# A change to a kernel

A Trainium2 kernel in raw Bass. Each change is traced through the code before it is run; then its result is given, and at the end why.

## The inputs

From the reference program:

~~~python
kernel_name = 'mk_flamingo_gated_d1_seqx_r2_96e7a1'
_drawn_inputs = setup_inputs
def setup_inputs(seed: int=0):
    np.random.seed(seed)
    _w = jnp.asarray
    def _rec_inputs():
        import jax
        import jax.numpy as jnp
        _rk = jax.random.key(seed)
        x = -7.109e-05 + 0.9999 * jax.random.normal(jax.random.fold_in(_rk, 1), (4, 1024, 2048), jnp.float32)
        _lenS = 1024 - jax.random.randint(jax.random.fold_in(_rk, 7), (4,), 0, max(1, 1024 // 4) + 1, jnp.int32)
        _lenS2 = 64 - jax.random.randint(jax.random.fold_in(_rk, 8), (4,), 0, max(1, 64 // 4) + 1, jnp.int32)
        _ctx_4096P = jax.random.normal(jax.random.fold_in(_rk, 11), (4, 16, 2048), jnp.float32)
        _ctx_4096c = jax.random.dirichlet(jax.random.fold_in(_rk, 511), 0.3 * jnp.ones((16,), jnp.float32), (4, 64))
        _ctx_4096t = jnp.einsum('bsk,bkd->bsd', _ctx_4096c, _ctx_4096P)
        _ctx_4096t = _ctx_4096t * jax.lax.rsqrt(jnp.mean(jnp.square(_ctx_4096t)) + 1e-12) * 0.953939
        ctx_4096 = -0.00010331 + 0.999899 * (_ctx_4096t + 0.3 * jax.random.normal(jax.random.fold_in(_rk, 611), (4, 64, 2048), jnp.float32))
        _g = jax.random.normal(jax.random.fold_in(_rk, 9001), (2, 1), jnp.float32)
        _g = jnp.sign(_g) * jnp.maximum(jnp.abs(_g), 1.0) + (_g == 0) * 1.0
        g_xattn = _g[0]
        g_ffn = _g[1]
        return (x, ctx_4096, g_xattn, g_ffn)
    x, ctx_4096, g_xattn, g_ffn = _rec_inputs()
    def _L0_xattn_setup():
        import jax, jax.numpy as jnp
        import numpy as np
        key = jax.random.key(seed)
        k1, k2 = jax.random.split(key)
        B, Lq, Lk, D = (16, 512, 1024, 2048)
        query = jax.random.normal(k1, (B, Lq, D), dtype=jnp.float32)
        key_t = jax.random.normal(k2, (B, Lk, D), dtype=jnp.float32)
        return {'query': query, 'key': key_t}
    _L0_xattn_all = _L0_xattn_setup()
    _L0_xattn_in = {k: v for k, v in _L0_xattn_all.items() if k in ()}
    del _L0_xattn_all
    def _L0_ffn_setup():
        import jax, jax.numpy as jnp
        import numpy as np
        def binarize_weight(W):
            alpha = jnp.mean(jnp.abs(W), axis=tuple(range(1, W.ndim)), keepdims=True)
            return alpha * jnp.sign(W)
        key = jax.random.key(seed)
        k1, k2, k3 = jax.random.split(key, 3)
        B, S, D_IN, D_OUT = (4, 1024, 2048, 2048)
        x = jax.random.normal(k1, (B, S, D_IN), dtype=jnp.float32)
        weight_real = jax.random.normal(k2, (D_OUT, D_IN), dtype=jnp.float32)
        bias = jax.random.normal(k3, (D_OUT,), dtype=jnp.float32)
        return {'x': x, 'weight_real': weight_real, 'bias': bias}
    _L0_ffn_all = _L0_ffn_setup()
    _L0_ffn_in = {k: v for k, v in _L0_ffn_all.items() if k in ('weight_real', 'bias')}
    del _L0_ffn_all
    return {'x': x, 'ctx_4096': ctx_4096, 'g_xattn': g_xattn, 'g_ffn': g_ffn, 'L0_ffn_weight_real': _L0_ffn_in['weight_real'], 'L0_ffn_bias': _L0_ffn_in['bias']}
def setup_inputs(seed=0):
    import zlib
    import numpy as np
    out = dict(_drawn_inputs(seed))
    spreads = {}
    factors = {}
    for name, (base, spread) in spreads.items():
        noise = np.random.default_rng([zlib.crc32(name.encode()), seed]).standard_normal(out[name].shape)
        drawn = base * np.exp(spread * noise) if base else spread * noise
        out[name] = jnp.asarray(drawn.astype(out[name].dtype))
    for name, factor in factors.items():
        out[name] = (out[name] * factor).astype(out[name].dtype)
    return out
~~~

## The kernel

This version passes the check below. Parts that the changes do not touch are left out, as marked.

~~~python
import concourse.bass as bass
from concourse import mybir
from contextlib import ExitStack
P = 128
BANK = 512
GROUP = BANK // P
LN_SCALE = 2.0 ** 10
PROB_SCALE = 2.0 ** 14
KEY_TOP = 2.0 ** 14
EPS = 1e-5
def flamingo_gated_kernel(
    nc: bass.Bass,
# ... lines 13 to 19 left out
):
    F32, F16, I32 = mybir.dt.float32, mybir.dt.float16, mybir.dt.int32
# ... lines 22 to 24 left out
    NB, S, D = x.shape
    NKEY = ctx_keys.shape[1]
    DO = weight.shape[0]
    NT = NB * S // P
    ND = D // P
    NC = D // BANK
    NG = ND // GROUP
# ... lines 32 to 34 left out
    RX, RW, RB = 4, 4, 3
# ... lines 36 to 39 left out
    assert NKEY * 2 == P and D == DO and NC == 4 and NG == 4 and NB == 4
    assert TILES_PER_BATCH == 2 * STEPS and NT == FIRST + STEPS * LOOPS + 5
    x_t = x.rearrange("b (t p) d -> (b t) p d", p=P)
# ... lines 43 to 45 left out
    w_t = weight.rearrange("(t p) (a h n) -> t h p a n", p=P, a=4, h=2)
    SCORES_AT, PT_AT, C_AT, SPREAD_AT = 2, 4, {6: 0, 7: 1, 8: 2, 9: 3}, 8
    LATE_SCORES_AT, LATE_PT_AT, LATE_C_AT, LATE_SPREAD_AT = 9, 11, {12: 0, 13: 1, 14: 2, 15: 3}, 14
    LATE_FIRST_SPREAD_AT = 4
    PAIR_BLOCKS = 32
    PAIR_SPREAD = {3: 2, 15: 3}
# ... lines 52 to 62 stand in the diff
        def sb(name, shape, dt=F32):
            return ctx.enter_context(nc.sbuf_tensor(name, shape, dt))
        def psum(name, shape):
# ... lines 66 to 73 stand in the diff
        kt_cur = sb("kt_cur", [P, ND, P], F16)
        kd_cur = sb("kd_cur", [P, 2, D], F16)
        xr = sb("xr", [P, RX, D])
        x1t = sb("x1t", [P, 2, 2, D], F16)
        qt = sb("qt", [P, 2, D], F16)
        xs1 = sb("xs1", [P, D])
        xn1 = sb("xn1", [P, D])
        xn2 = sb("xn2", [P, D])
        xs2 = sb("xs2", [P, D])
        factors = sb("factors", [P, 2, 4])
        spread = sb("spread", [P, 2, 4])
        same_i = sb("same_i", [P, P])
# ... lines 86 to 92 stand in the diff
        ones = sb("ones", [P, P])
        alpha_in = sb("alpha_in", [P, GROUP, P])
        abs_sum = sb("abs_sum", [P, 2 * NW])
        logits = sb("logits", [P, NKEY])
        ex = sb("ex", [P, NKEY])
        prob = sb("prob", [P, 2, NKEY], F16)
        pt = sb("pt", [P, P], F16)
        st1 = sb("st1", [P, NC, 6])
        st2 = sb("st2", [P, NC, 6])
# ... lines 102 to 124 left out
        kscale = sb("kscale", [P, 1])
        lscale = sb("lscale", [P, 1])
        neg_lscale = sb("neg_lscale", [P, 1])
        gates = sb("gates", [P, 2])
        tanh_g = sb("tanh_g", [P, 2])
# ... lines 130 to 133 left out
        s_ps = psum("s_ps", [P, BANK])
        setup_ps = psum("setup_ps", [P, RB, BANK])
        pt_ps = s_ps[:, 2 * P:2 * P + P // 2].bitcast(F16)
        consts_in = sem("consts_in")
        bias_in = sem("bias_in")
        ctx_in = [sem(f"ctx_in{i}") for i in range(2)]
        x_in = [sem(f"x_in{s}") for s in range(RX)]
        out_done = [sem(f"out_done{s}") for s in range(RX)]
        w_in = [sem(f"w_in{s}") for s in range(RW)]
        kts_stored = [sem(f"kts_stored{i}") for i in range(2)]
        khl_stored = [sem(f"khl_stored{i}") for i in range(2)]
        kt_in = sem("kt_in")
        kd_in = sem("kd_in")
        xs1_in = sem("xs1_in")
        moved2 = sem("moved2")
        ones_set = sem("ones_set")
        ident_zero = sem("ident_zero")
        ident_set = sem("ident_set")
        ident16_set = sem("ident16_set")
# ... lines 153 to 157 left out
        kchain = sem("kchain")
        tanh_set = sem("tanh_set")
        gchain = sem("gchain")
        khl_high = sem("khl_high")
        khl_low = sem("khl_low")
        k_tr = sem("k_tr")
        k_high = sem("k_high")
        k_low = sem("k_low")
# ... lines 166 to 178 left out
        factors_set = sem("factors_set")
        spread_full = sem("spread_full")
        spread_set = sem("spread_set")
# ... lines 182 to 194 left out
        pt_full = sem("pt_full")
        pt_set = sem("pt_set")
# ... lines 197 to 214 left out
        def columns(row, h):
            return row.rearrange("p (a h n) -> p h a n", a=4, h=2)[:, h]
        def laid_out(slot, h):
            return xr[:, slot, D // 2 * h:D // 2 * (h + 1)].rearrange("p (a n) -> p a n", a=4)
# ... lines 219 to 221 left out
        def move_x1(queue, u):
            queue.wait_ge(xn2_set, u + 1)
            move_to_quadrants(queue, xs2, xn2, moved2)
        block = ctx.enter_context(nc.Block())
        @block.sync
        def _(sp):
            def load_quadrants(u):
                if not (isinstance(u, int) and u == 0):
                    sp.wait_ge(turned1, u)
# ... lines 231 to 244 stand in the diff
                    sp.wait_ge(w_tr, 2 * before + 2)
                    if before % 2 == 0:
                        sp.wait_ge(abs_dve, before // 2 + 1)
                    else:
                        sp.wait_ge(abs_act, before // 2 + 1)
# ... lines 250 to 274 stand in the diff
                    load_quadrants(2 if h == RW + 5 else 3)
            load_quadrants(4)
            def store(u, r):
                sp.wait_ge(y_added, 7 if isinstance(u, int) and u == 0 else u * NC + NC)
                sp.dma_start(out_t[u], xr[:, r, :]).then_inc(out_done[r], 16)
            def reload(u, r, times):
                sp.wait_ge(out_done[r], times * 16)
                sp.dma_start(xr[:, r, :], x_t[u + RX]).then_inc(x_in[r], 16)
            store(0, 0)
            reload(0, 0, 1)
            move_x1(sp, 3)
            store(1, 1)
# ... lines 287 to 294 stand in the diff
                    store(t - 1, (r - 1) % RX)
                    reload(t - 1, (r - 1) % RX, i + (FIRST + j - 1) // RX + 1)
                    load_quadrants(t + 3)
                    if j == 2:
                        batch = (i + 2) // 2
                        sp.wait_ge(scores_ready, i * STEPS + 2 * STEPS)
                        load_kt(batch)
                        sp.wait_ge(c_ready, i * STEPS * NC + 2 * STEPS * NC)
                        load_kd(batch)
                    move_x1(sp, t + 2)
            for t in range(FIRST + STEPS * LOOPS, NT):
                store(t - 1, (t - 1) % RX)
                if t + 3 < NT:
                    reload(t - 1, (t - 1) % RX, (t - 1) // RX + 1)
                    load_quadrants(t + 3)
                if t + 2 < NT:
                    move_x1(sp, t + 2)
            store(NT - 1, (NT - 1) % RX)
            for r in range(RX):
                sp.wait_ge(out_done[r], 16 * (NT // RX))
        @block.gpsimd
        def _(pool):
            nc.gpsimd.memset(ident[:, :], 0.0).then_inc(ident_zero, 1)
            pool.wait_ge(ident_zero, 1)
            nc.gpsimd.affine_select(out=ident[:, :], in_=ident[:, :], compare_op=ALU.not_equal, fill=1.0, base=0,
                                    pattern=[[-1, P]], channel_multiplier=1).then_inc(ident_set, 1)
# ... lines 321 to 324 left out
            def rstd(u, mv, ve, r, mr, nm, mv_set, ve_set, r_set, mr_set, nm_set):
# ... lines 326 to 330 left out
                nc.gpsimd.tensor_tensor(mr[:, :], mv[:, 0:1], r[:, :], ALU.mult).then_inc(mr_set, 1)
                pool.wait_ge(mr_set, u + 1)
                nc.gpsimd.tensor_tensor(nm[:, :], zero[:, :], mr[:, :], ALU.subtract).then_inc(nm_set, 1)
            def rstd1(u):
                rstd(u, mv1, ve1, r1, mr1, nm1, mv1_set, ve1_set, r1_set, mr1_set, nm1_set)
            def rstd2(u):
                rstd(u, mv2, ve2, r2, mr2, nm2, mv2_set, ve2_set, r2_set, mr2_set, nm2_set)
            def add_bias(u, r):
                pool.wait_ge(xn2_set, u + 1)
                nc.gpsimd.tensor_tensor(xr[:, r, :], xr[:, r, :], bias_b[:, :], ALU.add).then_inc(x1b_set, 1)
# ... lines 341 to 360 stand in the diff
            add_bias(2, 2)
            rstd2(3)
            add_bias(3, 3)
            rstd1(4)
            rstd1(5)
            rstd2(4)
            add_bias(4, 0)
            def step(t, r, attention=True, ln1=True):
                if ln1:
                    rstd1(t + 3)
                if attention:
                    rstd2(t + 2)
                    add_bias(t + 2, (r + 2) % RX)
# ... lines 374 to 379 left out
        def _(act):
            def normalise1(u):
                act.wait_ge(spread_full, u + 1)
                nc.scalar.copy(spread[:, :, :].rearrange("p a b -> p (a b)"), s_ps[:, 0:8]).then_inc(spread_set, 1)
                act.wait_ge(spread_set, u + 1)
                act.wait_ge(xs1_in, u * 64 + 64)
                for c in range(4):
                    last = nc.scalar.activation(xs1[:, chunk(c)], xs1[:, chunk(c)], ACT.Identity,
                                                bias=spread[:, 1, c:c + 1], scale=spread[:, 0, c:c + 1])
                last.then_inc(xs1_set, 1)
# ... lines 390 to 395 left out
            def high_q(u):
                act.wait_ge(turned1, u + 1)
                if not (isinstance(u, int) and u == 0):
                    act.wait_ge(scores_ready, u)
                nc.scalar.activation(qt[:, 0, :], xn1[:, :], ACT.Copy, scale=LN_SCALE).then_inc(q_high, 1)
            def high_x1(u, slot):
                act.wait_ge(turned2, u + 1)
                if not isinstance(u, int) or u >= 3:
                    act.wait_ge(y_ready, u * NC - NC)
                elif u == 2:
                    act.wait_ge(y_ready, 7)
                nc.scalar.activation(x1t[:, slot, 0, :], xn2[:, :], ACT.Copy, scale=LN_SCALE).then_inc(x1_high, 1)
            def exp(u):
                act.wait_ge(neg_max_set, u + 1)
                nc.scalar.activation(ex[:, :], logits[:, :], ACT.Exp, bias=neg_max[:, :], scale=lscale[:, :],
                                     accum_out=sum_ex[:, :]).then_inc(ex_set, 1)
            def copy_pt(u):
                if not (isinstance(u, int) and u == 0):
                    act.wait_ge(c_ready, u * NC)
                act.wait_ge(pt_full, u + 1)
                nc.scalar.copy(pt[:, :], pt_ps).then_inc(pt_set, 1)
            def sign_group(m):
                w, g = m // NG, m % NG
                act.wait_ge(w_tr, m + 1)
                nc.scalar.activation(wsign[:, GROUP * g:GROUP * (g + 1), P * w:P * (w + 1)],
                                     setup_ps[:, setup_order.index(("w", m)) % RB, :].rearrange("p (a b) -> p a b", a=GROUP),
                                     ACT.Sign).then_inc(w_signed, 1)
            def abs_half(h):
                act.wait_ge(w_in[h % RW], 16 * (h // RW + 1))
                act.wait_ge(w_tr, 2 * h + 2)
                nc.scalar.activation(wstage[:, h % RW, :], wstage[:, h % RW, :], ACT.Abs,
                                     accum_out=abs_sum[:, h:h + 1]).then_inc(abs_act, 1)
            def sign_tile(w):
                for m in range(NG * w, NG * (w + 1)):
                    sign_group(m)
                abs_half(2 * w + 1)
            def key_high(i, g):
                act.wait_ge(k_tr, NG * i + g + 1)
                src = setup_ps[:, setup_order.index(("keys", NG * i + g)) % RB, :].rearrange(
                    "p (a b k) -> p b a k", a=GROUP, b=2)
                for b in range(2):
# ... lines 437 to 474 stand in the diff
                    sign_group(CHUNK_GROUPS + 2 * k)
                    sign_group(CHUNK_GROUPS + 1 + 2 * k)
                    if k % 2 == 1:
                        abs_half(2 * (GROUP + k // 2) + 1)
                if k in PAIR_SPREAD:
                    normalise1(PAIR_SPREAD[k])
                if k in (6, 18):
                    high_q(2 if k == 6 else 3)
                if k in PAIR_SCORES:
                    exp(PAIR_SCORES[k])
                if k in PAIR_PT:
                    copy_pt(PAIR_PT[k])
# ... lines 487 to 492 left out
            normalise1(4)
# ... lines 494 to 518 left out
        def _(dve):
            def norm_stats1(u, r, n):
                if n == 0:
                    dve.wait_ge(x_in[r], (u - r) * (16 // RX) + 16)
                nc.vector.bn_stats(st1[:, n, :], xr[:, r, chunk(n)]).then_inc(stats1, 1)
            def stats1_done(u):
                dve.wait_ge(stats1, u * NC + NC)
            def norm_mean1(u):
                nc.vector.bn_aggr(mv1[:, :], st1[:, :, :].rearrange("p a b -> p (a b)")).then_inc(mv1_set, 1)
            def stats2_done(u):
                dve.wait_ge(stats2, u * NC + NC)
            def norm_mean2(u):
                nc.vector.bn_aggr(mv2[:, :], st2[:, :, :].rearrange("p a b -> p (a b)")).then_inc(mv2_set, 1)
            def ln1_mean(u, r):
                for n in range(NC):
                    norm_stats1(u, r, n)
                stats1_done(u)
                norm_mean1(u)
            def turn(dst, src):
                for h in range(2):
                    last = nc.vector.transpose(
# ... lines 540 to 542 left out
            def place_factors(u):
                dve.wait_ge(nm1_set, u + 1)
                nc.vector.tensor_scalar(factors[:, 0, :], own_c[:, :], r1[:, 0:1], None, ALU.mult)
                nc.vector.tensor_scalar(factors[:, 1, :], own_c[:, :], nm1[:, 0:1], None, ALU.mult).then_inc(factors_set, 1)
            def turn_q(u):
                dve.wait_ge(xs1_set, u + 1)
                turn(xn1, xs1).then_inc(turned1, 1)
            def turn_x1(u):
                dve.wait_ge(moved2, u * 64 + 64)
                turn(xn2, xs2).then_inc(turned2, 1)
            def low_q(u):
                dve.wait_ge(q_high, u + 1)
                nc.vector.scalar_tensor_tensor(out=qt[:, 1, :], in0=xn1[:, :], scalar=LN_SCALE, in1=qt[:, 0, :],
                                               op0=ALU.mult, op1=ALU.subtract).then_inc(q_set, 1)
            def low_x1(u, slot):
                dve.wait_ge(x1_high, u + 1)
                nc.vector.scalar_tensor_tensor(out=x1t[:, slot, 1, :], in0=xn2[:, :], scalar=LN_SCALE,
                                               in1=x1t[:, slot, 0, :], op0=ALU.mult, op1=ALU.subtract).then_inc(x1t_set, 1)
            def max_logits(u):
# ... lines 562 to 567 left out
                nc.vector.tensor_scalar(neg_max[:, :], row_max[:, :], neg_lscale[:, 0:1], None,
                                        ALU.mult).then_inc(neg_max_set, 1)
            def split_probs(u):
                dve.wait_ge(ex_set, u + 1)
                nc.vector.tensor_scalar(prob[:, 0, :], ex[:, :], PROB_SCALE, None, ALU.mult).then_inc(prob_high, 1)
                nc.vector.reciprocal(rec_ex[:, :], sum_ex[:, :]).then_inc(rec_set, 1)
                dve.wait_ge(prob_high, u + 1)
                nc.vector.scalar_tensor_tensor(out=prob[:, 1, :], in0=ex[:, :], scalar=PROB_SCALE, in1=prob[:, 0, :],
                                               op0=ALU.mult, op1=ALU.subtract).then_inc(prob_set, 1)
                dve.wait_ge(rec_set, u + 1)
                nc.vector.tensor_scalar(coef[:, :], rec_ex[:, :], gx[:, 0:1], None, ALU.mult).then_inc(coef_set, 1)
            def add_attention(u, r, n):
                dve.wait_ge(c_ready, u * NC + (n + 1))
                if n == 0:
                    dve.wait_ge(coef_set, u + 1)
                nc.vector.scalar_tensor_tensor(out=xr[:, r, chunk(n)], in0=c_ps[:, n % 2, :], scalar=coef[:, 0:1],
                                               in1=xr[:, r, chunk(n)], op0=ALU.mult, op1=ALU.add).then_inc(x1_set, 1)
            def norm_stats2(u, r, n):
                dve.wait_ge(x1_set, u * NC + (n + 1))
                nc.vector.bn_stats(st2[:, n, :], xr[:, r, chunk(n)]).then_inc(stats2, 1)
            def scale_y(t, n, r):
# ... lines 589 to 591 left out
                nc.vector.tensor_tensor(ytmp[:, bank, :], y_ps[:, bank, :], alpha_b[:, chunk(n)],
                                        ALU.mult).then_inc(y_scaled, 1)
# ... lines 594 to 603 left out
            def sum_abs(w):
                h = 2 * w
                dve.wait_ge(w_in[h % RW], 16 * (h // RW + 1))
                nc.vector.tensor_reduce(abs_sum[:, h:h + 1], wstage[:, h % RW, :], X, ALU.add,
                                        apply_absolute_value=True).then_inc(abs_dve, 1)
            def spread_alpha(w):
                dve.wait_ge(abs_dve, w + 1)
                dve.wait_ge(abs_act, w + 1)
                if w >= GROUP:
                    dve.wait_ge(alpha_tr, w // GROUP)
                nc.vector.tensor_scalar(alpha_in[:, w % GROUP, :], ones[:, :], abs_sum[:, 2 * w:2 * w + 1],
                                        abs_sum[:, 2 * w + 1:2 * w + 2], ALU.mult, ALU.add).then_inc(alpha_in_set, 1)
            def take_alpha(n):
                dve.wait_ge(alpha_tr, n + 1)
                nc.vector.tensor_scalar(alpha_b[:, chunk(n)], setup_ps[:, setup_order.index(("alpha", n)) % RB, :],
                                        gy[:, 0:1], None, ALU.mult).then_inc(alpha_set, 1)
            def key_low(i, g):
                dve.wait_ge(k_high, NG * i + g + 1)
                src = setup_ps[:, setup_order.index(("keys", NG * i + g)) % RB, :].rearrange(
                    "p (a b k) -> p b a k", a=GROUP, b=2)
                for b in range(2):
                    dst = kts[i][:, b, GROUP * g:GROUP * (g + 1), :]
# ... lines 626 to 647 stand in the diff
            dve.wait_ge(kchain, 1)
            nc.vector.tensor_scalar(kinv[:, :], kpow[:, :], 2.0 ** -90, 1.0 / KEY_TOP, ALU.max, ALU.mult).then_inc(kchain, 1)
            dve.wait_ge(kchain, 2)
            nc.vector.reciprocal(kscale[:, :], kinv[:, :]).then_inc(kchain, 1)
            dve.wait_ge(kchain, 3)
            nc.vector.tensor_scalar(lscale[:, :], kinv[:, :], 1.0 / LN_SCALE, None, ALU.mult).then_inc(kchain, 1)
            nc.vector.tensor_scalar(neg_lscale[:, :], kinv[:, :], -1.0 / LN_SCALE, None, ALU.mult).then_inc(kchain, 1)
            dve.wait_ge(tanh_set, 1)
            nc.vector.tensor_scalar(gx[:, :], tanh_g[:, 0:1], kinv[:, 0:1], 1.0 / PROB_SCALE, ALU.mult,
                                    ALU.mult).then_inc(gchain, 1)
# ... lines 658 to 712 stand in the diff
                    spread_alpha(GROUP + k // 2)
                if k in (1, 13):
                    u = 2 if k == 1 else 3
                    ln1_mean(u, u)
                if k in (2, 14):
                    place_factors(2 if k == 2 else 3)
                if k in (5, 17):
                    turn_q(2 if k == 5 else 3)
                if k in (6, 18):
                    low_q(2 if k == 6 else 3)
                if k in PAIR_SCORES:
                    max_logits(PAIR_SCORES[k])
                    split_probs(PAIR_SCORES[k])
                if k in PAIR_C:
                    u, n = PAIR_C[k]
                    add_attention(u, u, n)
                    norm_stats2(u, u, n)
# ... lines 730 to 737 stand in the diff
                    finish_y(k // 4 % 2, k // 8, k // 4 % 2)
                if k == 26:
                    turn_x1(2)
                if k == 28:
                    low_x1(2, 0)
            finish_y(1, 3, 1)
            ln1_mean(4, 0)
            finish_y(2, 0, 2)
            place_factors(4)
            turn_x1(3)
            turn_q(4)
            low_x1(3, 1)
            low_q(4)
            finish_y(2, 1, 2)
            ln1_mean(5, 1)
            place_factors(5)
# ... lines 754 to 756 left out
            for n in range(NC):
# ... lines 758 to 806 left out
        def _(pe):
            def through_bank(kind, src, done):
                n = setup_order.index(kind)
                if n >= RB:
                    what, m = setup_order[n - RB]
                    pe.wait_ge({"keys": k_low, "w": w_signed, "alpha": alpha_set}[what], m + 1)
                for b in range(GROUP):
                    last = nc.tensor.transpose(setup_ps[:, n % RB, P * b:P * (b + 1)], src(b), ident[:, :])
                last.then_inc(done, 1)
            def transpose_keys(i, g):
                if g == 0:
                    pe.wait_ge(ctx_in[i], 32)
                rows = xr[:, 2 + i, D // 2 * (g // 2):D // 2 * (g // 2 + 1)].rearrange("p (m k) -> p k m", k=8)
                through_bank(("keys", NG * i + g), lambda b: rows[:, GROUP * (g % 2) + b], k_tr)
            def transpose_w(m):
                h = m // 2
                if m % 2 == 0:
                    pe.wait_ge(w_in[h % RW], 16 * (h // RW + 1))
                rows = wstage[:, h % RW, :].rearrange("p (m k) -> p k m", k=8)
                through_bank(("w", m), lambda b: rows[:, GROUP * (m % 2) + b], w_tr)
            def transpose_alpha(n):
                pe.wait_ge(alpha_in_set, GROUP * (n + 1))
                through_bank(("alpha", n), lambda b: alpha_in[:, b, :], alpha_tr)
            def spread_factors(u):
                if isinstance(u, int) and u == 0:
                    pe.wait_ge(spreader_set, 5)
                pe.wait_ge(factors_set, u + 1)
                nc.tensor.matmul(s_ps[:, 0:8], same_i[:, :], factors[:, :, :].rearrange("p a b -> p (a b)"), start=True,
                                 stop=True).then_inc(spread_full, 1)
            def scores(u):
                pe.wait_ge(q_set, u + 1)
                for k in range(ND):
                    for part in range(2):
                        last = nc.tensor.matmul(s_ps[:, 0:P], qt[:, part, P * k:P * (k + 1)], kt_cur[:, k, :],
                                                start=(k == 0 and part == 0), stop=(k == ND - 1 and part == 1))
                last.then_inc(scores_ready, 1)
            def transpose_probs(u):
                pe.wait_ge(prob_set, u + 1)
                nc.tensor.transpose(pt_ps, prob[:, :, :].rearrange("p a b -> p (a b)"), ident16[:, :]).then_inc(pt_full, 1)
            def attend(u, n):
                if n == 0:
                    pe.wait_ge(pt_set, u + 1)
                if not (isinstance(u, int) and u == 0 and n < 2):
                    pe.wait_ge(x1_set, u * NC + (n - 1))
                for part in range(2):
                    last = nc.tensor.matmul(c_ps[:, n % 2, :], pt[:, :], kd_cur[:, part, chunk(n)],
                                            start=(part == 0), stop=(part == 1))
                last.then_inc(c_ready, 1)
            def ffn_block(bank, slot, n, q):
                for k in range(4 * q, 4 * q + 4):
                    for part in range(2):
                        last = nc.tensor.matmul(y_ps[:, bank, :], x1t[:, slot, part, P * k:P * (k + 1)],
                                                wsign[:, k, chunk(n)], start=(k == 0 and part == 0),
# ... lines 860 to 890 stand in the diff
                    if tile == 0:
                        pe.wait_ge(w_signed, CHUNK_GROUPS * (n + 1))
                    if n == 0:
                        pe.wait_ge(x1t_set, tile + 1)
                    if n > 0:
                        pe.wait_ge(y_scaled, 2 * n + tile - 1)
                ffn_block(tile, tile, n, q)
                if k < 24:
                    transpose_w(CHUNK_GROUPS + 2 * k)
                    transpose_w(CHUNK_GROUPS + 1 + 2 * k)
                if k in PAIR_ALPHA:
                    transpose_alpha(PAIR_ALPHA[k])
                if k in PAIR_SPREAD:
                    spread_factors(PAIR_SPREAD[k])
# ... lines 905 to 910 left out
            def step(t, r, attention=True, ln1=True, keys=None, late=False):
# ... lines 912 to 914 left out
                for k in range(BLOCKS):
                    n, q = k // 4, k % 4
                    if q == 0:
                        pe.wait_ge(y_scaled, t * NC + (n - 1))
                    ffn_block(n % 2, r % 2, n, q)
                    if late and k == LATE_FIRST_SPREAD_AT:
                        spread_factors(t + 2)
                    if ln1 and k == spread_at:
                        spread_factors(t + 3)
                    if attention:
                        if k == scores_at:
                            if keys is not None:
                                pe.wait_ge(kt_in, keys)
                            scores(t + 2)
                        if k == pt_at:
# ... lines 930 to 936 stand in the diff
                for j in range(STEPS):
                    step(i * STEPS + (FIRST + j), (FIRST + j) % RX, keys=i * 16 + 32 if j == 3 else None)
            for t in range(FIRST + STEPS * LOOPS, NT):
                step(t, t % RX, attention=t + 2 < NT, ln1=t + 3 < NT)
_INS = ['x', 'ctx_4096', 'g_xattn', 'g_ffn', 'L0_ffn_weight_real', 'L0_ffn_bias']
_OUTS = [((4, 1024, 2048), 'float32')]
def kernel(**inputs):
# ... lines 944 to 949 left out
    for name in _INS:
        a = _np.ascontiguousarray(inputs[name])
        arrays[f"in_{name}_dram"] = a
        args.append(nc.dram_tensor(f"in_{name}_dram", a.shape, _mybir.dt.from_np(a.dtype), kind="ExternalInput").ap())
# ... lines 954 to 960 left out
~~~

## The check

Each version is built for the chip and then run in the instruction-level simulator with its race detector on. The run must end, and the outputs must be finite and agree with the reference within bounds. A version can fail by a data race, a semaphore race, a deadlock, NaN or inf, wrong values, a read of memory that it has not written, or a refusal by the build. The simulator fills memory that was never written with NaN and refuses most reads of bytes that still belong to an earlier tile. The race detector takes semaphore waits and drains, with what follows from them, as order. Queue order serves between TensorE's matmuls and transposes, except in the row-tile case below; on another engine it does not order a compute instruction's write after an earlier compute instruction's read, whatever the distance. It also counts as data races, when nothing orders them, two engines on one PSUM bank and 32-partition quadrant, reads included; two matmuls from different row tiles of one tiling mode into one bank and quadrant; and two Pool instructions in which different Q7 cores both read or both write the same 16 partitions, the cores being counted from each operand's start partition. A wait on an engine's compute instruction covers its earlier compute instructions. Most reads of SBUF or PSUM bytes last written under another tensor's name are refused, padding included.

## Change 1, to the kernel above

~~~diff
--- before.py
+++ after.py
@@ -52,11 +52,15 @@
     PAIR_SCORES = {8: 2, 20: 3}
     PAIR_PT = {10: 2, 22: 3}
     PAIR_C = {11: (2, 0), 12: (2, 1), 13: (2, 2), 14: (2, 3), 23: (3, 0), 24: (3, 1), 25: (3, 2), 26: (3, 3)}
-    PAIR_ALPHA = {7: 1, 15: 2, 23: 3}
+    PAIR_ALPHA = {1: 0, 9: 1, 17: 2, 25: 3}
     CHUNK_GROUPS = NG * GROUP
-    setup_order = [("keys", n) for n in range(2 * NG)] + [("w", m) for m in range(CHUNK_GROUPS)] + [("alpha", 0)]
-    for n in range(1, NC):
-        setup_order += [("w", m) for m in range(CHUNK_GROUPS * n, CHUNK_GROUPS * (n + 1))] + [("alpha", n)]
+    setup_order = [("keys", n) for n in range(NG)] + [("w", m) for m in range(8)]
+    setup_order += [("keys", n) for n in range(NG, 2 * NG)] + [("w", m) for m in range(8, CHUNK_GROUPS)]
+    for k in range(PAIR_BLOCKS):
+        if k < 24:
+            setup_order += [("w", CHUNK_GROUPS + 2 * k), ("w", CHUNK_GROUPS + 2 * k + 1)]
+        if k in PAIR_ALPHA:
+            setup_order += [("alpha", PAIR_ALPHA[k])]
     def seq_y(t, n):
         return 2 * n + t if isinstance(t, int) and t < 2 else t * 4 + n
     with ExitStack() as ctx:
@@ -66,8 +70,8 @@
             return ctx.enter_context(nc.psum_tensor(name, shape, F32))
         def sem(name):
             return ctx.enter_context(nc.semaphore(name))
-        kt_dram = nc.dram_tensor("kt_dram", [NB, P, ND * P], F16, kind="Internal").ap()
-        kd_dram = nc.dram_tensor("kd_dram", [NB, P, 2 * D], F16, kind="Internal").ap()
+        kt_dram = nc.dram_tensor("kt_dram", [NB - 1, P, ND * P], F16, kind="Internal").ap()
+        kd_dram = nc.dram_tensor("kd_dram", [NB - 1, NKEY, 2 * D], F16, kind="Internal").ap()
         wsign = sb("wsign", [P, ND, DO], F16)
         alpha_b = sb("alpha_b", [P, DO])
         bias_b = sb("bias_b", [P, DO])
@@ -86,7 +90,7 @@
         own_c = sb("own_c", [P, 4])
         ytmp = sb("ytmp", [P, 2, BANK])
         wstage = sb("wstage", [P, RW, D // 2])
-        kts = [b[:, :].bitcast(F16).rearrange("p (b a k) -> p b a k", b=2, a=ND) for b in (xs2, xn2)]
+        kts = [b[:, :].bitcast(F16).rearrange("p (b a k) -> p b a k", b=2, a=ND) for b in (xn2, xs2)]
         khl = x1t
         ident = sb("ident", [P, P])
         ident16 = sb("ident16", [P, P], F16)
@@ -231,14 +235,14 @@
                 for a in range(4):
                     sp.dma_start(xs1[Q * a:Q * (a + 1), :].rearrange("p (c n) -> p c n", c=4),
                                  x_q[u, a]).then_inc(xs1_in, 16)
-            sp.dma_start(xr[:, 0, :], x_t[0]).then_inc(x_in[0], 16)
-            load_quadrants(0)
+            sp.dma_start(gates[:, 0:1], g_xattn.partition_broadcast(P)).then_inc(consts_in, 16)
+            sp.dma_start(gates[:, 1:2], g_ffn.partition_broadcast(P)).then_inc(consts_in, 16)
             for i in range(2):
                 for h in range(2):
                     sp.dma_start(xr[:, 2 + i, D // 2 * h:D // 2 * (h + 1)].rearrange("p (a n) -> p a n", a=4),
                                  ctx_t[i, h]).then_inc(ctx_in[i], 16)
-            sp.dma_start(gates[:, 0:1], g_xattn.partition_broadcast(P)).then_inc(consts_in, 16)
-            sp.dma_start(gates[:, 1:2], g_ffn.partition_broadcast(P)).then_inc(consts_in, 16)
+            sp.dma_start(xr[:, 0, :], x_t[0]).then_inc(x_in[0], 16)
+            load_quadrants(0)
             def load_w(h):
                 if h >= RW:
                     before = h - RW
@@ -250,25 +254,29 @@
                 sp.dma_start(wstage[:, h % RW, :].rearrange("p (a n) -> p a n", a=4),
                              w_t[h // 2, h % 2]).then_inc(w_in[h % RW], 16)
             def load_kt(batch):
-                sp.dma_start(kt_cur[:, :, :].rearrange("p a b -> p (a b)"), kt_dram[batch]).then_inc(kt_in, 16)
+                sp.dma_start(kt_cur[:, :, :].rearrange("p a b -> p (a b)"), kt_dram[batch - 1]).then_inc(kt_in, 16)
             def load_kd(batch):
-                sp.dma_start(kd_cur[:, :, :].rearrange("p a b -> p (a b)"), kd_dram[batch]).then_inc(kd_in, 16)
+                for c in range(2):
+                    sp.dma_start(kd_cur[NKEY * c:NKEY * (c + 1), :, :].rearrange("p a b -> p (a b)"),
+                                 kd_dram[batch - 1]).then_inc(kd_in, 16)
             for h in range(RW):
                 load_w(h)
                 if h == 1:
                     sp.dma_start(xr[:, 1, :], x_t[1]).then_inc(x_in[1], 16)
-            sp.dma_start(bias_b[:, :], bias.partition_broadcast(P)).then_inc(bias_in, 16)
-            sp.wait_ge(kts_stored[0], 16)
-            load_kt(0)
-            sp.wait_ge(khl_stored[0], 16 * 4)
-            load_kd(0)
+            sp.wait_ge(k_low, NG)
+            sp.dma_start(kt_cur[:, :, :], kts[0][:, 0]).then_inc(kt_in, 16)
+            sp.wait_ge(khl_low, 1)
+            for c in range(2):
+                sp.dma_start(kd_cur[NKEY * c:NKEY * (c + 1), :, :], khl[0:NKEY, 0, :, :]).then_inc(kd_in, 16)
             load_quadrants(1)
-            for i in range(2):
-                load_w(RW + 2 * i)
-                load_w(RW + 2 * i + 1)
-                sp.wait_ge(k_tr, NG * (i + 1))
-                sp.wait_ge(khl_low, i + 1)
-                sp.dma_start(xr[:, 2 + i, :], x_t[2 + i]).then_inc(x_in[2 + i], 16)
+            for h in range(RW, RW + 4):
+                load_w(h)
+                if h == RW + 1:
+                    sp.dma_start(bias_b[:, :], bias.partition_broadcast(P)).then_inc(bias_in, 16)
+                    sp.dma_start(xr[:, 2, :], x_t[2]).then_inc(x_in[2], 16)
+            sp.wait_ge(k_tr, 2 * NG)
+            sp.wait_ge(khl_low, 2)
+            sp.dma_start(xr[:, 3, :], x_t[3]).then_inc(x_in[3], 16)
             for h in range(RW + 4, 2 * NW):
                 load_w(h)
                 if h in (RW + 5, RW + 15):
@@ -287,8 +295,10 @@
             load_quadrants(5)
             reload(1, 1, 1)
             move_x1(sp, 4)
-            sp.wait_ge(kts_stored[1], 16)
-            sp.wait_ge(khl_stored[1], 16 * 4)
+            sp.wait_ge(kts_stored[0], 16)
+            sp.wait_ge(kts_stored[1], 32)
+            sp.wait_ge(khl_stored[0], 16)
+            sp.wait_ge(khl_stored[1], 16 * 2)
             with sp.Fori(0, LOOPS) as i:
                 for j in range(STEPS):
                     t, r = i * STEPS + (FIRST + j), (FIRST + j) % RX
@@ -341,20 +351,25 @@
             rstd1(0)
             pool.wait_ge(kmax_set, 1)
             nc.gpsimd.partition_all_reduce(kmax_all[:, :], kmax[:, :], P, bass.bass_isa.ReduceOp.max).then_inc(kmax_all_set, 1)
-            for i in range(2):
+            def store_keys(i):
                 pool.wait_ge(k_low, NG * (i + 1))
-                pool.dma_start(kt_dram[2 * i:2 * i + 2].rearrange("b p n -> p b n"),
-                               kts[i].rearrange("p b a k -> p b (a k)")).then_inc(kts_stored[i], 16)
+                for b in range(2):
+                    if 2 * i + b > 0:
+                        pool.dma_start(kt_dram[2 * i + b - 1].rearrange("p (a k) -> p a k", a=ND),
+                                       kts[i][:, b]).then_inc(kts_stored[i], 16)
                 pool.wait_ge(khl_low, i + 1)
                 for b in range(2):
-                    for c in range(2):
-                        pool.dma_start(kd_dram[2 * i + b, NKEY * c:NKEY * (c + 1), :],
+                    if 2 * i + b > 0:
+                        pool.dma_start(kd_dram[2 * i + b - 1],
                                        khl[NKEY * b:NKEY * (b + 1), i, :, :].rearrange("p a b -> p (a b)")).then_inc(khl_stored[i], 16)
+            store_keys(0)
             rstd1(1)
+            store_keys(1)
+            rstd2(0)
             pool.wait_ge(gchain, 3)
-            for u in range(2):
-                rstd2(u)
-                add_bias(u, u)
+            add_bias(0, 0)
+            rstd2(1)
+            add_bias(1, 1)
             rstd1(2)
             rstd1(3)
             rstd2(2)
@@ -437,38 +452,51 @@
                     last = nc.scalar.activation(kts[i][:, b, GROUP * g:GROUP * (g + 1), 0:NKEY], src[:, b], ACT.Copy,
                                                 scale=kscale[:, :])
                 last.then_inc(k_high, 1)
-            act.wait_ge(consts_in, 32)
-            nc.scalar.activation(tanh_g[:, :], gates[:, :], ACT.Tanh).then_inc(tanh_set, 1)
-            normalise1(0)
-            act.wait_ge(kchain, 4)
-            for i in range(2):
-                for g in range(NG):
-                    key_high(i, g)
+            def khl_high_part(i):
                 act.wait_ge(ctx_in[i], 32)
                 for h in range(2):
                     last = nc.scalar.activation(columns(khl[:, i, 0, :], h), laid_out(2 + i, h), ACT.Copy,
                                                 scale=kscale[:, :])
                 last.then_inc(khl_high, 1)
-                if i == 0:
-                    high_q(0)
+            act.wait_ge(consts_in, 32)
+            nc.scalar.activation(tanh_g[:, :], gates[:, :], ACT.Tanh).then_inc(tanh_set, 1)
+            act.wait_ge(kchain, 4)
+            for g in range(NG):
+                key_high(0, g)
+            normalise1(0)
+            khl_high_part(0)
+            high_q(0)
             sign_tile(0)
             sign_tile(1)
+            exp(0)
+            key_high(1, 0)
+            key_high(1, 1)
+            copy_pt(0)
+            key_high(1, 2)
+            key_high(1, 3)
+            khl_high_part(1)
             normalise1(1)
-            exp(0)
-            sign_tile(2)
             high_q(1)
-            copy_pt(0)
-            sign_tile(3)
-            act.wait_ge(kts_stored[1], 16)
+            act.wait_ge(kts_stored[0], 16)
+            act.wait_ge(kt_in, 16)
             normalise2(0, 0)
+            act.wait_ge(kts_stored[1], 32)
             move_x1(act, 0)
+            for m in range(8, 14):
+                sign_group(m)
+                if m == 11:
+                    abs_half(5)
             exp(1)
             copy_pt(1)
-            act.wait_ge(khl_stored[0], 16 * 4)
+            sign_group(14)
+            sign_group(15)
+            abs_half(7)
+            act.wait_ge(khl_stored[0], 16)
+            act.wait_ge(kd_in, 32)
             high_x1(0, 0)
             normalise2(1, 1)
             move_x1(act, 1)
-            act.wait_ge(khl_stored[1], 16 * 4)
+            act.wait_ge(khl_stored[1], 16 * 2)
             high_x1(1, 1)
             for k in range(PAIR_BLOCKS):
                 if k < 24:
@@ -626,22 +654,29 @@
                     last = nc.vector.scalar_tensor_tensor(out=dst[:, :, NKEY:], in0=src[:, b], scalar=kscale[:, 0:1],
                                                           in1=dst[:, :, 0:NKEY], op0=ALU.mult, op1=ALU.subtract)
                 last.then_inc(k_low, 1)
+            def khl_low_part(i):
+                dve.wait_ge(khl_high, i + 1)
+                for h in range(2):
+                    last = nc.vector.scalar_tensor_tensor(
+                        out=columns(khl[:, i, 1, :], h), in0=laid_out(2 + i, h), scalar=kscale[:, 0:1],
+                        in1=columns(khl[:, i, 0, :], h), op0=ALU.mult, op1=ALU.subtract)
+                last.then_inc(khl_low, 1)
             nc.vector.memset(ones[:, :], 1.0).then_inc(ones_set, 1)
-            ln1_mean(0, 0)
             dve.wait_ge(ident_set, 1)
             nc.vector.tensor_reduce(own_c[:, :], ident[:, :].rearrange("p (i c) -> p c i", c=4), X,
                                     ALU.add).then_inc(spreader_set, 1)
             for a in range(4):
                 nc.vector.tensor_reduce(same_i[:, Q * a:Q * (a + 1)], ident[:, :].rearrange("p (i c) -> p i c", c=4), X,
                                         ALU.add).then_inc(spreader_set, 1)
+            nc.vector.tensor_copy(ident16[:, :], ident[:, :]).then_inc(ident16_set, 1)
             dve.wait_ge(spreader_set, 5)
-            place_factors(0)
             for i in range(2):
                 dve.wait_ge(ctx_in[i], 32)
                 nc.vector.tensor_reduce(kmax2[:, i:i + 1], xr[:, 2 + i, :], X, ALU.max,
                                         apply_absolute_value=True).then_inc(kmax2_set, 1)
             dve.wait_ge(kmax2_set, 2)
             nc.vector.tensor_reduce(kmax[:, :], kmax2[:, :], X, ALU.max).then_inc(kmax_set, 1)
+            ln1_mean(0, 0)
             dve.wait_ge(kmax_all_set, 1)
             nc.vector.tensor_scalar(kpow[:, :].bitcast(I32), kmax_all[:, :].bitcast(I32), 0x7F800000, None,
                                     ALU.bitwise_and).then_inc(kchain, 1)
@@ -658,55 +693,52 @@
             nc.vector.tensor_scalar(gy[:, :], tanh_g[:, 1:2], 1.0 / (D * LN_SCALE), None, ALU.mult).then_inc(gchain, 1)
             dve.wait_ge(kchain, 5)
             dve.wait_ge(gchain, 2)
-            for i in range(2):
-                for g in range(NG):
-                    key_low(i, g)
-                if i == 0:
-                    turn_q(0)
-                dve.wait_ge(khl_high, i + 1)
-                for h in range(2):
-                    last = nc.vector.scalar_tensor_tensor(
-                        out=columns(khl[:, i, 1, :], h), in0=laid_out(2 + i, h), scalar=kscale[:, 0:1],
-                        in1=columns(khl[:, i, 0, :], h), op0=ALU.mult, op1=ALU.subtract)
-                last.then_inc(khl_low, 1)
-                if i == 0:
-                    low_q(0)
-            nc.vector.tensor_copy(ident16[:, :], ident[:, :]).then_inc(ident16_set, 1)
+            key_low(0, 0)
+            place_factors(0)
+            for g in range(1, NG):
+                key_low(0, g)
+            turn_q(0)
+            khl_low_part(0)
+            low_q(0)
             ln1_mean(1, 1)
             sum_abs(0)
             place_factors(1)
             sum_abs(1)
-            dve.wait_ge(bias_in, 16)
-            nc.vector.tensor_scalar(bias_b[:, :], bias_b[:, :], tanh_g[:, 1:2], None, ALU.mult).then_inc(gchain, 1)
             max_logits(0)
             split_probs(0)
-            sum_abs(2)
-            turn_q(1)
-            low_q(1)
-            dve.wait_ge(ones_set, 1)
-            spread_alpha(0)
-            spread_alpha(1)
+            for g in range(NG):
+                key_low(1, g)
+            khl_low_part(1)
             for n in range(NC):
                 add_attention(0, 0, n)
                 norm_stats2(0, 0, n)
             stats2_done(0)
+            turn_q(1)
             norm_mean2(0)
+            low_q(1)
+            sum_abs(2)
+            dve.wait_ge(ones_set, 1)
+            spread_alpha(0)
+            spread_alpha(1)
+            dve.wait_ge(bias_in, 16)
+            nc.vector.tensor_scalar(bias_b[:, :], bias_b[:, :], tanh_g[:, 1:2], None, ALU.mult).then_inc(gchain, 1)
+            sum_abs(3)
             max_logits(1)
-            sum_abs(3)
             split_probs(1)
-            spread_alpha(2)
-            spread_alpha(3)
             for n in range(NC):
                 add_attention(1, 1, n)
                 norm_stats2(1, 1, n)
             stats2_done(1)
+            turn_x1(0)
             norm_mean2(1)
-            turn_x1(0)
             low_x1(0, 0)
-            take_alpha(0)
+            spread_alpha(2)
+            spread_alpha(3)
             turn_x1(1)
             low_x1(1, 1)
             for k in range(PAIR_BLOCKS):
+                if k - 1 in PAIR_ALPHA:
+                    take_alpha(PAIR_ALPHA[k - 1])
                 if k < 24 and k % 2 == 0:
                     sum_abs(GROUP + k // 2)
                 if k < 24 and k % 2 == 1:
@@ -730,8 +762,6 @@
                     if n == NC - 1:
                         stats2_done(u)
                         norm_mean2(u)
-                if k in PAIR_ALPHA:
-                    take_alpha(PAIR_ALPHA[k])
                 if k % 4 == 3 and k < 31:
                     if k % 8 == 3:
                         dve.wait_ge(alpha_set, k // 8 + 1)
@@ -860,31 +890,36 @@
                                                 stop=(k == ND - 1 and part == 1))
                 if q == 3:
                     last.then_inc(y_ready, 1)
+            pe.wait_ge(ident_set, 1)
+            for g in range(NG):
+                transpose_keys(0, g)
             spread_factors(0)
-            pe.wait_ge(ident_set, 1)
-            for i in range(2):
-                for g in range(NG):
-                    transpose_keys(i, g)
             for m in range(8):
                 transpose_w(m)
+            pe.wait_ge(kt_in, 16)
             pe.wait_ge(spread_set, 1)
-            spread_factors(1)
-            pe.wait_ge(kt_in, 16)
-            pe.wait_ge(spread_set, 2)
             scores(0)
-            for m in range(8, 12):
-                transpose_w(m)
+            transpose_keys(1, 0)
+            transpose_keys(1, 1)
             pe.wait_ge(ident16_set, 1)
             transpose_probs(0)
-            pe.wait_ge(kd_in, 16)
+            transpose_keys(1, 2)
+            transpose_keys(1, 3)
+            pe.wait_ge(pt_set, 1)
+            spread_factors(1)
+            pe.wait_ge(kd_in, 32)
             for n in range(NC):
                 attend(0, n)
-                transpose_w(12 + n)
+                transpose_w(8 + n)
+            pe.wait_ge(spread_set, 2)
             scores(1)
+            transpose_w(12)
+            transpose_w(13)
             transpose_probs(1)
+            transpose_w(14)
+            transpose_w(15)
             for n in range(NC):
                 attend(1, n)
-            transpose_alpha(0)
             for k in range(PAIR_BLOCKS):
                 n, tile, q = k // 8, k // 4 % 2, k % 4
                 if q == 0:
@@ -930,7 +965,7 @@
                             transpose_probs(t + 2)
                         if k in c_at:
                             if c_at[k] == 0 and keys is not None:
-                                pe.wait_ge(kd_in, keys)
+                                pe.wait_ge(kd_in, 2 * keys)
                             attend(t + 2, c_at[k])
             step(2, 2, late=True)
             with pe.Fori(0, LOOPS) as i:
~~~

### Trace

1. Hunks in order.
 - `PAIR_ALPHA` becomes {1:0, 9:1, 17:2, 25:3}; `setup_order` is rebuilt (selects `setup_ps` bank n%3 and the bank waits).
 - `kt_dram` and `kd_dram` lose batch 0; `kd_dram` holds 64 rows per batch.
 - `kts` becomes (xn2, xs2).
 - sp: load order changes; batch 0 goes SBUF to SBUF into `kt_cur` and `kd_cur`; `kd_in` counts 32 per batch; waits before x_t[2], x_t[3] and the loop change.
 - Pool: `store_keys`, split by batch; rstd and bias order changes.
 - ACT and DVE: setup reordered; `take_alpha` moves to the block after its transpose.
 - PE: keys(1) interleave with weights; `spread_factors(1)` moves; `kd_in` waits become 32 and `2 * keys`.

2. Does PE issue order match `setup_order`? The list is keys0-3 at 0-3, w0-7 at 4-11, keys4-7 at 12-15, w8-15 at 16-23, then w16,w17, w18,w19, alpha0 at 28. PE issues keys(0,0..3), w0-7, keys(1,0..3), w8-11 between attends, w12,13, w14,15, then the pair loop with weights before alpha. They match, so every bank is awaited through its real last reader. Key readers are serial: `key_low` waits `k_high`, and PE waits `k_low`.

3. First trips. keys(0,3), n=3, waits k_low 1: ACT `key_high(0,0)` needs kchain 4, DVE `key_low(0,0)` kchain 5 and gchain 2. kchain needs kmax_all_set; Pool runs `rstd1(0)` first, which uses the mean from `ln1_mean(0,0)`. DVE raises kmax_set, then runs `ln1_mean(0,0)`, then waits kmax_all_set, so no cycle. `place_factors(0)` awaits nm1_set 1, already on its way. PE then spreads, ACT normalises after `key_high(0,3)`, and DVE `turn_q(0)` follows key_low(0,3).

4. w0..w2 wait k_low 2,3,4; w3 waits w_signed 1; w7 waits w_signed 5. ACT reaches `sign_tile(0)` after `high_q(0)`, needing turned1 1, which DVE supplies. `scores(0)` needs q_set 1 from `low_q(0)`. Before max_logits(0), `place_factors(1)` needs rstd1(1), behind store_keys(0): k_low 4 and khl_low 1, both done.

5. Middle. keys(1,0), (1,1), (1,2) wait w_signed 6, 7, 8, all before `exp(0)` on ACT. keys(1,3) waits k_low 5: ACT `key_high(1,0)` precedes copy_pt(0), and DVE split_probs(0) precedes key_low(1,0). `transpose_probs(0)` has prob_set 1 from the same split. w8, w9, w10 wait k_low 6,7,8.

6. Does w11 (n=19) waiting w_signed 9 deadlock? ACT signs m=8 only after `normalise1(1)`, `high_q(1)`, `normalise2(0,0)`, `move_x1(act, 0)`. These need attends 0..3 of tile 0, all issued before w11; the DVE turn_q(1), norm_mean2(0); and Pool store_keys(1), rstd2(0). store_keys(1) needs k_low 8 and khl_low 2, both before add_attention(0) on DVE. norm_mean2(0) follows turn_q(1), which needs xs1_set 2 from normalise1(1). The chain closes.

7. Next, w12 and w13 wait w_signed 10 and 11; ACT m=10 and 11 need w_tr 11 and 12, both available. `exp(1)` comes after m=13, and PE issues w12,w13 before transpose_probs(1). DVE before max_logits(1): low_q(1), sum_abs(2) needs load_w(4) (w_tr 2, abs_dve 1), bias_in follows load_w(5) (w_tr 4, abs_act 1), sum_abs(3) needs load_w(6) (w_tr 6, abs_dve 2). All are met. load_w(7) needs w_tr 8, abs_act 2, enough for abs_half(7). w14,w15 wait w_signed 12,13.

8. s_ps. `spread_factors(1)` writes columns 0:8 after `pe.wait_ge(pt_set, 1)`, so ACT has left the bank; the DVE read is covered by prob_set 1. ACT then copies the spread; PE's next s_ps write is scores(1), behind `pe.wait_ge(spread_set, 2)`. In between PE writes only c_ps and setup_ps. No conflict and no open accumulation group.

9. Can xn2 be overwritten while kts[0] is read? The DMAs that read it are the sp DMA (kt_in) and one Pool DMA (kts_stored[0]). ACT waits 16 on both before `normalise2(0, 0)`. `store_keys(0)` skips batch 0, so exactly one increment of 16. The body of `normalise2` is left out; `move_x1` waits xn2_set and moves xn2 to xs2, so xn2 is its product. xs2 = kts[1] has two stores, and ACT waits `kts_stored[1], 32` before the move.

10. khl = x1t. Slot 0: one Pool store (16) plus two sp copies (32), both awaited before high_x1(0,0); low_x1(0,0) follows x1_high. Slot 1: two stores, 32 awaited. Only the full sum of DMAs sharing a semaphore is ever waited for. DMA access to both SBUF sides is legal.

11. Shapes. kts[0][:,0] is [128,16,128], equal to kt_cur. khl[0:64,0] is [64,2,2048], equal to kd_cur[64c:64c+64]. Probabilities are transposed to (part,key) rows, so both halves need the same 64 keys: correct. Source completeness: k_low 4 and khl_low 1, the latter following khl_high 1.

12. xr[:,2] reload: k_low 4 covers k_tr 4 and the earlier kmax reduce; khl_low 1 covers ACT's read. xr[:,3] waits k_tr 8 and khl_low 2. Both close.

13. DRAM. `batch = (i + 2) // 2` runs 1,1,2,2,3,3 for six loops (STEPS 4, FIRST 3), so index 0..2 in a three-entry tensor. Writes go to 2i+b-1 = 0,1,2. sp waits 16/32 and 16/32 before the loop. Loop kd_in: iteration i makes the total 32(i+2), and `2 * keys` = 32i+64. kt_in stays 16(i+2). Loads are gated by c_ready, so the previous load was consumed.

14. Same-engine write-after-read on DVE. ln1_mean(1,1) rewrites st1 and mv1 after place_factors(0) waited nm1_set 1. turn_q(1) rewrites xn1: low_q(0)'s read is covered by c_ready through scores(0), ACT's by xs1_set 2. norm_stats2(1) rewrites st2: c_ready for tile 1 passes through copy_pt(1), after normalise2(0,0), hence after mv2. norm_mean2(1) now follows turn_x1(0). On Pool, rstd2(1) rewrites r2 after add_bias(0,0) waited xn2_set 1. ACT rewrites spread after spread_full 2, behind scores(0) and hence xs1_set 1.

15. Pair loop. alpha0 at k=1 needs alpha_in_set 4, from spread_alpha(0..3) before the loop. DVE spread_alpha(4) at k=1 waits alpha_tr 1 and abs_act 5; PE issues w18,w19 then alpha0 without needing DVE's k=1. w22 at k=3 waits alpha_set 1, taken at DVE k=2 before place_factors(2). finish at k=3 waits alpha_set 1. k=9: alpha1 needs 8 spreads (last at k=7); spread_alpha(8) waits alpha_tr 2; taken at k=10, before k=11. alpha2 at 17 needs 12 (k=15). alpha3 at 25 needs 16 (k=23), taken at 26, used at 27.

16. Remaining: `ident16` copy follows ident_set and PE waits ident16_set; spread_alpha waits ones_set; PE waits spreader_set 5; add_bias waits gchain 3, which DVE issues after spread_alpha(1) without needing Pool's bias. Each holds.

17. No fault was found. The riskiest access is ACT's overwrite of xn2 beneath the direct `kt_cur` copy, closed by `act.wait_ge(kt_in, 16)` with `act.wait_ge(kts_stored[0], 16)`. The residual risk is in the left-out bodies of rstd and normalise2. The forecast is a pass.

Verdict before the run: it passes the check (chance of passing: 84 in 100).

### Result

The version passed the check.

## Why change 1 passed

A near version failed with a data race:

~~~text
PsumBankConflict: PSUM bank conflict (core 0): PE WRITE(s_ps) and the earlier Activation READ(s_ps) both use PSUM bank 4, partitions 0-31, and nothing orders them: the earlier instruction is Activation instruction #33 and engine PE is only synchronized with Activation instructions through #30.
Prior Instruction I-776 : ACT TensorCopy wait:S[pt_full]>=1 out=[dt.float16@pt_set:[[128, 128], [1, 128]]] in=[dt.float16@s_ps_set+512:[[1024, 128], [1, 128]]]  update:S[pt_set]++1
[cut]
~~~

From that version to this one:

~~~diff
--- before.py
+++ after.py
@@ -906,4 +906,5 @@
             transpose_keys(1, 2)
             transpose_keys(1, 3)
+            pe.wait_ge(pt_set, 1)
             spread_factors(1)
             pe.wait_ge(kd_in, 32)
~~~

The tightest place is bank 4, `s_ps`. It holds the factor columns `s_ps[:, 0:8]`, the scores, and `pt_ps`, a view further along the same bank. This change moves `spread_factors(1)` from before `scores(0)` to after `transpose_probs(0)`, so its matmul writes the bank that ACT's `copy_pt(0)` reads. The columns are disjoint, but both the check and the Trainium skill's PSUM page count by bank and 32-partition quadrant.

`pe.wait_ge(pt_set, 1)` orders the two. It is the only line between the near version and this one. Without it, PE's latest tie to ACT at that point comes through `transpose_keys(1, 3)`. That is position 15 in `setup_order`; it reuses the bank of position 12 and waits `k_low` 5, hence `k_high` 5, the end of `key_high(1, 0)`. The two activations of `key_high(1, 1)` follow, then `copy_pt(0)`. This fits the message: PE is synchronised through #30, and the read that updates `pt_set` is #33. `factors_set` 2 adds nothing later on ACT.

In the kernel before the change, `spread_factors(1)` preceded `scores(0)` and hence `transpose_probs(0)`; the later PE writes to `s_ps` came after `attend(0, 0)` had waited `pt_set` 1.

The trace in hindsight. Step 8 decided it: it quotes `pe.wait_ge(pt_set, 1)` as what lets ACT leave the bank before columns 0:8 are written, which is the pair the near version's message names. Step 17 ranks the overwrite of xn2 under the `kt_cur` copy as riskiest; the near run shows a failure at the `s_ps` bank instead.

No step fails in its conclusion, but step 13 is loose: it says the loads are gated by `c_ready`, which holds for `load_kd`, while `load_kt` is gated by `scores_ready`. The bank waits, `kd_in` totals and alpha positions recount as written. Step 9 rested on the left-out body of `normalise2`, and step 14 partly on that of `rstd`. The pass settles those doubts for the simulator, along with the possible cycle at w11 in step 6. It settles nothing about the chip.

To carry over. When a matmul into a PSUM bank shared by several small results is moved, list every other engine's read or write of that bank and quadrant issued before the new place, disjoint columns included, and find the wait that puts the matmul behind each one.
